# A change to a kernel

A Trainium2 kernel in raw Bass. Each change is traced through the code before it is run; then its result is given, and at the end why.

## The inputs

From the reference program:

~~~python
kernel_name = 'mk_adj_resnorm_d4_adj_r2_2fde83'
~~~

The reference program's inputs, by name, type and shape:

~~~text
x: float32 [16, 512, 128]
adj: float32 [512, 512]
L0_gnn_weight: float32 [128, 128]
L0_gnn_bias: float32 [128]
L1_gnn_w3_w: float32 [128, 256]
L1_gnn_w3_b: float32 [128]
L1_gnn_u3_w: float32 [128, 128]
L1_gnn_u3_b: float32 [128]
L1_gnn_w4_w: float32 [128, 256]
L1_gnn_w4_b: float32 [128]
L1_gnn_w5_w: float32 [128, 256]
L1_gnn_w5_b: float32 [128]
L1_gnn_u5_w: float32 [128, 128]
L1_gnn_u5_b: float32 [128]
L2_gnn_W: float32 [128, 128]
L2_gnn_b: float32 [128]
L3_gnn_W: float32 [2, 128, 128]
L3_gnn_e: float32 [1, 128]
L3_gnn_bias: float32 [128]
~~~

## The kernel

This version passes the check below. Parts that the changes do not touch are left out, as marked.

~~~python
from contextlib import ExitStack
import concourse.bass as bass
from concourse import mybir
P = 128
B, N, D = 16, 512, 128
T = N // P
STEPS = 5
EPS_NORM, EPS_LN = 1e-12, 1e-5
NEG = -9000000000000000.0
LOWEST = -3.0e38
COUNT_CAP = 200.0
F32 = mybir.dt.float32
F32R = mybir.dt.float32r
BF16 = mybir.dt.bfloat16
I32 = mybir.dt.int32
ALU = mybir.AluOpType
ACT = mybir.ActivationFunctionType
L0, L2, L3 = 0, STEPS + 1, STEPS + 2
UNITS = B * (STEPS + 3)
LAST = B * STEPS
BLOCK = 32
BLOCKS = P // BLOCK
AFTER = B * (STEPS + 1)
SWAPPED = [*range(B, LAST), *range(AFTER, AFTER + B)]
LAGS = {"turn": (0, 0, 0, 0), "add": (2, 1, None, None), "stats": (2, 1, 1, 1), "norm": (4, 3, 2, 2), "split": (5, 4, 12, None),
        "cross": (5, None, 10, None), "back": (6, None, 13, None)}
RING = 8
LAST_PROMPT = 10
IN_STEP = 10
SLOTS = UNITS + 1 + LAGS["norm"][3] + 1
def stage(u):
    return u // B
def is_step(u):
    return B <= u < AFTER
def is_inner(u):
    return B <= u < LAST
def turn_lag(u):
    if stage(u) == L0:
        return 2
    if not is_step(u):
        return 1
    k = u - LAST
    return 4 + k // 4 if k <= IN_STEP else k - 5
def lag(what, u):
    if what == "add" and B - 2 <= u < B:
        return 1
    if stage(u) == L0 and what in ("stats", "norm", "split", "cross", "back"):
        return LAGS[what][0] + max(0, u - LAST_PROMPT)
    return LAGS[what][0 if stage(u) == L0 else 1 if is_step(u) else stage(u) - L2 + 2]
NORMED = sorted((u for u in range(UNITS) if not is_inner(u)), key=lambda u: (u + turn_lag(u), -u))
ADDED = [*range(B - 3), B - 2, B - 3, B - 1]
SPLIT = sorted((u for u in NORMED if stage(u) != L3), key=lambda u: u + turn_lag(u) + lag("split", u))
def norms_at(s, what):
    return [u for u in NORMED if lag(what, u) is not None and u + turn_lag(u) + lag(what, u) == s]
def by_dve(n):
    return T // 2 if n <= LAST_PROMPT or is_step(n) and n - LAST >= IN_STEP - 2 else 0
SHARED = [u for u in NORMED if by_dve(u)]
HALVES = (slice(0, T // 2), slice(T // 2, T))
ADJ_AT = 9
BEFORE_AT = 2
OWNER_AT = 4
WEIGHTS_AT = 13
CHOSEN_AT = [B + 10 + 3 * k for k in range(T)]
LATE_AT = [at + 2 for at in CHOSEN_AT]
VALUE_AT = [at + 2 for at in CHOSEN_AT]
SUM_AT = VALUE_AT[-1] + 4
WHOLE_AT = SUM_AT + T + 1
L2_AT = WHOLE_AT + T + 3
assert L2_AT + T <= 4 * B
DIAG_AT = LAST
DIAG_EXP_AT = AFTER + 3
EXP_AT = AFTER + 5
INV_AT = EXP_AT + T
MIX_AT = EXP_AT + T + 1
assert MIX_AT + T <= UNITS - B
DOWN_AT = 1 + LAGS["cross"][2]
OUT_AT = 1 + LAGS["norm"][3]
def turns_at(s):
    found = []
    if s == ADJ_AT:
        found.append(("adj", 0))
    if MIX_AT <= s < MIX_AT + T:
        found.append(("mix", s - MIX_AT))
    found += [("back", u) for u in norms_at(s, "cross") if stage(u) == L0]
    if s == BEFORE_AT:
        found.append(("before", 0))
    if s == OWNER_AT:
        found.append(("owner", 0))
    if WEIGHTS_AT <= s < WEIGHTS_AT + 2:
        found.append(("weights", s - WEIGHTS_AT))
    if s in CHOSEN_AT:
        found.append(("chosen", CHOSEN_AT.index(s)))
    if s in VALUE_AT:
        found.append(("value", VALUE_AT.index(s)))
    found += [("result", u) for u in norms_at(s, "turn") if is_step(u)]
    return found
TURNS = [x for s in range(SLOTS) for x in turns_at(s)]
TURN_NO = {x: i for i, x in enumerate(TURNS)}
SWAP_LAG = 6
Z_BEHIND = 0
def swaps(u):
    return sum(v <= u and v % 2 == u % 2 for v in SWAPPED)
def swap_lag(u):
    return 3 if is_step(u) else DOWN_AT
def read_by_act(turn):
    return turn[0] == "back"
def reads(k):
    return sum(read_by_act(x) == read_by_act(TURNS[k]) for x in TURNS[:k + 1])
def nth(order, u):
    return order.index(u) + 1
def flat(v):
    return v.rearrange("p a n -> p (a n)")
def graph_layers(nc, x, adj, w0, b0, w3, b3, u3, ub3, w4, b4, w5, b5, u5, ub5, w2, b2, wl3, e, bl3, mix_dram, d_dram, swap_dram, out):
    with ExitStack() as ctx:
        def sb(name, shape, dt=F32):
            return ctx.enter_context(nc.sbuf_tensor(name, shape, dt))
        def sem(name):
            return ctx.enter_context(nc.semaphore(name))
        def bank(name):
            return ctx.enter_context(nc.psum_tensor(name, [P, N], F32))
        res = sb("res", [P, B, T, D])
        nat_hi = sb("nat_hi", [P, B, T, D], F32R)
        nat_lo = sb("nat_lo", [P, B, T, D], F32R)
        feat = sb("feat", [P, B, N])
        adj_hi = sb("adj_hi", [P, T, N], F32R)
        adj_lo = sb("adj_lo", [P, T, N], F32R)
        with nc.sbuf_tensor("mix", [P, T, N], F32) as mix:
            pass
        eye_hi = sb("eye_hi", [P, T, N], F32R)
        with nc.sbuf_tensor("chosen", [P, T, N], F32R) as chosen:
            pass
        with ExitStack() as again:
            _, d_cols = (again.enter_context(nc.sbuf_tensor(n, [P, w], F32)) for n, w in (("above_d_cols", (T - 1) * N), ("d_cols", N)))
        eye_lo = sb("eye_lo", [P, T, N], F32R)
        later = sb("later", [P, T, N])
        with nc.sbuf_tensor("rows", [P, T, N], F32) as rows:
            pass
        with nc.sbuf_tensor("share_rows", [P, 2, N], F32) as share_rows:
            pass
        feat_hi, feat_lo, reset_hi, reset_lo = (sb(n, [P, N], F32R) for n in ("feat_hi", "feat_lo", "reset_hi", "reset_lo"))
        agg_hi = sb("agg_hi", [P, 2, N], F32R)
        with nc.sbuf_tensor("agg_all", [P, 2, N], F32) as agg_all:
            pass
        agg_lo = sb("agg_lo", [P, 2, N], F32R)
        gate_r = sb("gate_r", [P, 2, N])
        gate_z = sb("gate_z", [P, 2, N])
        cand = sb("cand", [P, 2, N])
        W_R, W_ZR, W_H, U_GATE, U_CAND = range(5)
        w_hi = sb("w_hi", [P, 5, D], F32R)
        w_lo = sb("w_lo", [P, 5, D], F32R)
        W_L0, W_L2, W_L3, W_SELF = range(4)
        with ExitStack() as again:
            _, owner_hi, owner_lo = (again.enter_context(nc.sbuf_tensor(n, [P, w * P], t))
# ... lines 154 to 159 left out
        ident = sb("ident", [P, P])
        ones = sb("ones", [P, P])
        B_R, B_Z, B_H = range(3)
# ... lines 163 to 174 left out
        SHARE_DIAG, SHARE_REST = range(2)
        shares = sb("shares", [P, 2, T])
        before, upto = (gate_r[:, 1, i:i + 1] for i in range(2))
# ... lines 178 to 194 left out
        turn_ps = [bank(f"turn_ps{i}") for i in range(2)]
# ... lines 196 to 218 left out
        x_hi_made, x_lo_made = sem("x_hi_made"), sem("x_lo_made")
        agg_done, agg_hi_made, agg_lo_made = sem("agg_done"), sem("agg_hi_made"), sem("agg_lo_made")
        gate_done = sem("gate_done")
        z_done, cand_done = sem("z_done"), sem("cand_done")
        feat_hi_made, feat_lo_made = sem("feat_hi_made"), sem("feat_lo_made")
        r_made = sem("r_made")
        reset_made, reset_hi_made, reset_lo_made = sem("reset_made"), sem("reset_hi_made"), sem("reset_lo_made")
        z_made, cand_made = sem("z_made"), sem("cand_made")
        diff_made, move_made, state_made = sem("diff_made"), sem("move_made"), sem("state_made")
        turned = sem("turned")
        weighed = sem("weighed")
        swapped, swap_hi_made, swap_lo_made = sem("swapped"), sem("swap_hi_made"), sem("swap_lo_made")
        swap_out, swap_in = ([sem(f"{n}{i}") for i in range(2)] for n in ("swap_out", "swap_in"))
        turn_read, turn_read_act, rows_read = sem("turn_read"), sem("turn_read_act"), sem("rows_read")
        squared, length_made, shift_made = sem("squared"), sem("length_made"), sem("shift_made")
        seeded, bias_seeded, bits_set = sem("seeded"), sem("bias_seeded"), sem("bits_set")
        half_done, eps_added, last_normed = sem("half_done"), sem("eps_added"), sem("last_normed")
        mean_negated = sem("mean_negated")
        statted, aggregated = sem("statted"), sem("aggregated")
        rstd_made = sem("rstd_made")
        normed, normed_act = sem("normed"), sem("normed_act")
        split_hi_made, split_lo_made = sem("split_hi_made"), sem("split_lo_made")
        l2_hi_made, mix_hi_made = sem("l2_hi_made"), sem("mix_hi_made")
        def sums(n):
            return res[:, n % B, :, :] if n < AFTER else layer_ps[n % 4][:, :].rearrange("p (t d) -> p t d", t=T)
        def last_sums():
            one, two = layer_ps[(UNITS - 1) % 4], agg_ps[UNITS % 2]
            return [ps[:, :].rearrange("p (t d) -> p t d", t=T)[:, part, :] for ps, part in zip((one, two), HALVES)]
        def wait_normed(eng, u):
            if by_dve(u):
                eng.wait_ge(normed, nth(SHARED, u))
            if by_dve(u) < T:
                eng.wait_ge(normed_act, nth(NORMED, u))
        block = ctx.enter_context(nc.Block())
        @block.sync
        def _(sp):
            def col(v):
                return v.rearrange("(d o) -> d o", o=1)
            def row(v):
                return v.rearrange("(o d) -> o d", o=1)
            def load_x(b):
                sp.dma_start(res[:, b, :, :], x[b].rearrange("(p t) d -> p t d", t=T)).then_inc(x_in[b], 16)
            for t in range(T):
                if t == T // 2:
# ... lines 263 to 279 left out
            sp.dma_start(e_last[:, :], e[0:1, P - 1:P].to_broadcast([P, 1])).then_inc(param_in, 16)
            for b in range(5, B):
                load_x(b)
            sp.wait_ge(eye_lo_made, T)
            sp.dma_start(adj_hi[:, :, :].bitcast(F32), eye_hi[:, :, :].bitcast(F32)).then_inc(adj_copied, 16)
            sp.dma_start(adj_lo[:, :, :].bitcast(F32), eye_lo[:, :, :].bitcast(F32)).then_inc(adj_copied, 16)
            cells = mix_dram.rearrange("n m -> (n m)")[0:N * N:N + 1].rearrange("(p t) -> p t", t=T)
            def swap(u):
                sp.wait_ge(swapped, nth(SWAPPED, u))
                sp.dma_start(swap_dram[u % B], cand[:, u % 2, :]).then_inc(swap_out[u % 2], 16)
            def swap_back(u):
                sp.wait_ge(swap_out[u % 2], 16 * swaps(u))
                if swaps(u) > 1:
                    sp.wait_ge(swap_in[u % 2], 16 * BLOCKS * (swaps(u) - 1))
                if u >= AFTER:
                    sp.wait_ge(turn_read, reads(TURN_NO["result", u - B]))
                blocks = swap_dram[u % B].rearrange("(a i) (k q d) -> a q i k d", a=BLOCKS, q=BLOCKS, k=T)
                for j in range(BLOCKS):
                    part = slice(j * BLOCK, (j + 1) * BLOCK)
                    if u < AFTER:
                        to = nat_lo[part, u % B, :, :].rearrange("i k (a d) -> i k a d", a=BLOCKS).bitcast(F32)
                        sp.dma_start(to, blocks[:, j].rearrange("a i k d -> i k a d")).then_inc(swap_in[u % 2], 16)
                    else:
                        to = feat[part, u % B, :].rearrange("d (k q i) -> d k q i", k=T, q=BLOCKS)
                        rows_of = swap_dram[u % B].rearrange("(q d) (k a i) -> a d k q i", q=BLOCKS, k=T, a=BLOCKS)
                        sp.dma_start(to, rows_of[j]).then_inc(swap_in[u % 2], 16)
            def slot(s):
                for u in SWAPPED:
                    if u + swap_lag(u) == s:
                        swap(u)
                for u in SWAPPED:
                    if u + swap_lag(u) + 1 == s:
                        swap_back(u)
                if s - 1 in VALUE_AT:
                    k = VALUE_AT.index(s - 1)
                    sp.wait_ge(max_made, k + 1)
                    sp.dma_start(mix_dram.rearrange("(p t) m -> p t m", t=T)[:, k, :], mix[:, k, :]).then_inc(mix_stored, 16)
                k = s - LATE_AT[-1] - 1
                if 0 <= k < T:
                    sp.wait_ge(late_added, T)
                    if k:
                        sp.wait_ge(rows_again, 16 * k)
                    sp.dma_start(later[:, k, :], adj.rearrange("(p t) m -> t p m", t=T)[k]).then_inc(rows_again, 16)
                if s == LATE_AT[-1] + 1:
                    sp.dma_start(w_all[:, W_SELF, :], wl3[0]).then_inc(last_in, 16)
                    sp.dma_start(w_all[:, W_L3, :], wl3[1]).then_inc(last_in, 16)
                if s == SUM_AT + 2:
                    sp.wait_ge(const_made, consts)
                    sp.wait_ge(mix_stored, 16 * T)
                    sp.dma_start(diag[:, :], cells, allow_slow_non_contiguous=True).then_inc(diag_in, 16)
                if s == WHOLE_AT + 3:
                    sp.wait_ge(d_stored, 16)
                    sp.wait_ge(turned, TURN_NO["value", T - 1] + 1)
                    sp.dma_start(d_cols[:, :], d_dram[0:1, :].to_broadcast([P, N])).then_inc(d_cols_in, 16)
                if s == L2_AT:
                    sp.wait_ge(diag_in, 16)
                    sp.dma_start(cells, lowest[:, :], allow_slow_non_contiguous=True).then_inc(diag_cut, 16)
                k = s - L2_AT - T
                if 0 <= k < T:
                    sp.wait_ge(diag_cut, 16)
                    sp.wait_ge(l2_lo_made, T)
                    sp.dma_start(later[:, k, :], mix_dram.rearrange("(p t) m -> t p m", t=T)[k]).then_inc(mix_loaded, 16)
                if s == INV_AT + 1:
                    sp.wait_ge(mix_loaded, 16 * T)
                    sp.wait_ge(shares_made, 2)
                    sp.dma_start(mix_dram[0:2].rearrange("a (t p) -> p a t", p=P), shares[:, :, :],
                                 allow_slow_non_contiguous=True).then_inc(shares_stored, 16)
                if s == INV_AT + 3:
                    sp.wait_ge(shares_stored, 16)
                    sp.wait_ge(gate_done, AFTER)
                    sp.wait_ge(cand_done, AFTER - B)
                    sp.dma_start(share_rows[:, :, :], mix_dram[0:2, :].rearrange("(o a) n -> o a n", o=1)
                                 .to_broadcast([P, 2, N])).then_inc(share_rows_in, 16)
                u = s - OUT_AT
                if UNITS - B <= u < UNITS - 1:
                    wait_normed(sp, u)
                    sp.dma_start(out[u % B].rearrange("(p t) d -> p t d", t=T), res[:, u % B, :, :]).then_inc(stored, 16)
            for s in range(SLOTS):
                slot(s)
            sp.wait_ge(last_normed, 1)
            sp.dma_start(out[B - 1].rearrange("(p t) d -> p t d", t=T), res[:, B - 1, :, :]).then_inc(stored, 16)
            sp.wait_ge(stored, 16 * B)
        PARAMS = 15 * 16
        @block.scalar
        def _(act):
            act.wait_ge(const_made, consts)
            act.activation(exp_sum[:, 0:1], neg[:, :], ACT.Sigmoid)
            for t in range(T):
                if t == 1:
                    act.wait_ge(x_in[0], 16)
                    act.activation(nat_hi[:, 0, :, :], res[:, 0, :, :], ACT.Copy).then_inc(x_hi_made, 1)
                act.wait_ge(eye_turned, t + 1)
                act.activation(eye_hi[:, :, t * P:(t + 1) * P], prep_ps[t][:, :].rearrange("p (k i) -> p k i", k=T),
                               ACT.Copy).then_inc(eye_hi_made, 1)
            for b in range(1, 3):
                act.wait_ge(x_in[b], 16)
                act.activation(nat_hi[:, b, :, :], res[:, b, :, :], ACT.Copy).then_inc(x_hi_made, 1)
            def norm(n, first, end):
                i = NORMED.index(n)
                act.wait_ge(rstd_made, i + 1)
                act.wait_ge(shift_made, i + 1)
                summed = sums(n)
                for t in range(first, end):
                    last = act.activation(res[:, n % B, t, :], summed[:, t, :], ACT.Identity,
                                          scale=rstd[:, i % RING, t:t + 1], bias=shift[:, i % RING, t:t + 1])
                if end == T:
                    last.then_inc(normed_act, 1)
            def slot(s):
                u = s - 2
                if is_step(u):
                    act.wait_ge(z_done, u - B + 1)
                    if u >= B + 2:
                        act.wait_ge(move_made, u - B - 1)
                    act.activation(gate_z[:, u % 2, :], gate_ps[u % 2][:, :], ACT.Sigmoid,
                                   bias=bias[:, B_Z:B_Z + 1]).then_inc(z_made, 1)
                for n in norms_at(s, "split"):
                    if stage(n) != L3:
                        wait_normed(act, n)
                        act.activation(nat_hi[:, n % B, :, :], res[:, n % B, :, :], ACT.Copy).then_inc(split_hi_made, 1)
                for n in norms_at(s, "back"):
                    if stage(n) == L0:
                        k = TURN_NO["back", n]
                        act.wait_ge(turned, k + 1)
                        act.activation(feat[:, n, :], turn_ps[k % 2][:, :], ACT.Copy).then_inc(turn_read_act, 1)
                for n in norms_at(s, "norm"):
                    if stage(n) == L0:
                        norm(n, by_dve(n), T)
                if s < UNITS - B:
                    act.wait_ge(agg_done, s + 1)
                    if s >= 2:
                        act.wait_ge(gate_done, s - 1)
                    act.activation((agg_hi if is_step(s) else agg_all)[:, s % 2, :], agg_ps[s % 2][:, :],
                                   ACT.Copy).then_inc(agg_hi_made, 1)
                k = s - MIX_AT
                if 0 <= k < T:
                    n = TURN_NO["mix", k]
                    act.wait_ge(turned, n + 1)
                    act.wait_ge(agg_done, AFTER)
                    act.activation(adj_hi[:, k, :], turn_ps[n % 2][:, :], ACT.Copy).then_inc(mix_hi_made, 1)
                if s == DIAG_EXP_AT:
                    act.wait_ge(diag_less_max, 1)
# ... lines 421 to 433 left out
                    if is_step(u - 2):
                        act.wait_ge(reset_lo_made, u - 2 - B + 1)
                    act.activation(gate_r[:, u % 2, :], gate_ps[u % 2][:, :], ACT.Sigmoid,
                                   bias=bias[:, B_R:B_R + 1]).then_inc(r_made, 1)
                if is_step(s):
                    if s == B:
                        act.wait_ge(turned, TURN_NO["adj", 0] + 1)
                    if s > B:
                        act.wait_ge(gate_done, s)
                    act.wait_ge(turn_read_act, min(s - B + 1, B) if s < 2 * B else B)
                    if s >= 2 * B:
                        act.wait_ge(state_made, s - 2 * B + 1)
                    act.activation(feat_hi[:, :], feat[:, s % B, :], ACT.Copy).then_inc(feat_hi_made, 1)
                for n in norms_at(s, "norm"):
                    if by_dve(n) == 0 and B <= n < UNITS - 1:
                        norm(n, 0, T // 2)
                u = s - 1
                if is_step(u):
                    act.wait_ge(reset_made, u - B + 1)
                    if u > B:
                        act.wait_ge(cand_done, u - B)
                    act.activation(reset_hi[:, :], gate_r[:, u % 2, :], ACT.Copy).then_inc(reset_hi_made, 1)
                u = s - SWAP_LAG
                if is_inner(u):
                    act.wait_ge(swap_in[u % 2], 16 * BLOCKS * swaps(u))
                    act.activation(flat(nat_hi[:, u % B, :, :]), flat(nat_lo[:, u % B, :, :]).bitcast(F32),
                                   ACT.Copy).then_inc(swap_hi_made, 1)
                for n in norms_at(s, "norm"):
                    if stage(n) != L0 and n < UNITS - 1:
# ... lines 463 to 469 left out
                if s < B:
# ... lines 471 to 473 left out
                    if s >= 4:
                        act.wait_ge(rows_read, nth(ADDED, s - 4))
                    act.activation(layer_ps[s % 4][:, :].rearrange("p (t d) -> p t d", t=T),
                                   bias_rows[:, C_L0:C_L0 + 1, :].to_broadcast([P, T, D]), ACT.Copy).then_inc(bias_seeded, 1)
                if s + 3 < B:
                    act.wait_ge(x_in[s + 3], 16)
                    act.activation(nat_hi[:, s + 3, :, :], res[:, s + 3, :, :], ACT.Copy).then_inc(x_hi_made, 1)
                if s == ADJ_AT:
                    n = TURN_NO["adj", 0]
                    act.wait_ge(turned, n + 1)
                    act.wait_ge(adj_copied, 32)
                    for k in range(T):
# ... lines 486 to 526 left out
        def _(pool):
            steps = [0]
            def link(ins):
                steps[0] += 1
                ins.then_inc(chain_pool, 1)
                pool.wait_ge(chain_pool, steps[0])
# ... lines 533 to 543 left out
            pool.iota(kcol_int[:, :], [[1, 1]], base=1, channel_multiplier=1).then_inc(const_made, 1)
            pool.wait_ge(const_made, consts)
            def slot(s):
                u = s - SWAP_LAG - 1
                if is_inner(u):
                    pool.wait_ge(swap_hi_made, u - B + 1)
                    pool.wait_ge(agg_hi_made, s + 1)
                    pool.tensor_tensor(flat(nat_lo[:, u % B, :, :]), flat(nat_lo[:, u % B, :, :]).bitcast(F32),
                                       flat(nat_hi[:, u % B, :, :]).bitcast(F32), ALU.subtract).then_inc(swap_lo_made, 1)
                for n in norms_at(s, "back"):
                    if stage(n) == L2:
                        pool.wait_ge(share_rows_in, 16)
                        pool.wait_ge(swap_in[n % 2], 16 * BLOCKS * swaps(n))
                        if s < UNITS:
                            pool.wait_ge(agg_done, s + 1)
                        pool.tensor_tensor(feat[:, n % B, :], feat[:, n % B, :], share_rows[:, SHARE_DIAG, :],
                                           ALU.mult).then_inc(weighed, 1)
                if s == 2:
                    pool.wait_ge(param_in, PARAMS)
                    for i, at in enumerate((RAW_W4, RAW_W3, RAW_W5)):
                        link(pool.tensor_tensor(folded[:, i, :], raw[:, at:at + D], raw[:, at + D:at + 2 * D], ALU.add))
                    for i, a, b in ((B_R, 1, 3), (B_Z, 0, 3), (B_H, 2, 4)):
                        pool.tensor_tensor(bias[:, i:i + 1], bias_raw[:, a:a + 1], bias_raw[:, b:b + 1], ALU.add)
                    pool.tensor_tensor(folded[:, 1, :], folded[:, 1, :], folded[:, 0, :], ALU.subtract).then_inc(folded_made, 1)
                for n in norms_at(s, "turn"):
                    if stage(n) == L0:
                        r = length[:, n % 4, :]
                        pool.wait_ge(squared, T * (n + 1))
                        link(pool.tensor_scalar(r, r, EPS_NORM ** 2, None, ALU.max))
                        pool.tensor_tensor(r, r, half[:, :], ALU.pow).then_inc(length_made, 1)
                for n in norms_at(s, "stats"):
                    i = NORMED.index(n)
                    if n >= UNITS - 2:
                        pool.wait_ge(eps_added, n - UNITS + 3)
                        pool.tensor_tensor(rstd[:, i % RING, :], mean_var[:, i % RING, :, 1], half[:, :],
                                           ALU.pow).then_inc(rstd_made, 1)
                        if n == UNITS - 2:
                            pool.wait_ge(mean_negated, 1)
                            pool.wait_ge(rstd_made, i + 1)
                            pool.tensor_tensor(shift[:, i % RING, :], shift[:, i % RING, :], rstd[:, i % RING, :],
                                               ALU.mult).then_inc(shift_made, 1)
                        continue
                    pool.wait_ge(aggregated, i + 1)
                    r = mean_var[:, i % RING, :, 1]
                    back = shift[:, i % RING, :]
                    link(pool.tensor_scalar(back, mean_var[:, i % RING, :, 0], -1.0, None, ALU.mult))
                    link(pool.tensor_scalar(r, r, EPS_LN, None, ALU.add))
                    pool.tensor_tensor(rstd[:, i % RING, :], r, half[:, :], ALU.pow).then_inc(rstd_made, 1)
                    pool.wait_ge(rstd_made, i + 1)
                    pool.tensor_tensor(back, back, rstd[:, i % RING, :], ALU.mult).then_inc(shift_made, 1)
                if s == SUM_AT + T:
                    pool.wait_ge(row_sum_made, T)
                    link(pool.tensor_scalar(row_sum[:, :], row_sum[:, :], 1.0, None, ALU.add))
                    pool.tensor_tensor(row_d[:, :], row_sum[:, :], half[:, :], ALU.pow).then_inc(row_d_made, 1)
                if s == DIAG_AT:
                    pool.wait_ge(max_made, T)
                    pool.wait_ge(diag_in, 16)
                    pool.tensor_tensor(diag[:, :], diag[:, :], row_max[:, :], ALU.add).then_inc(diag_less_max, 1)
# ... lines 602 to 604 left out
        def _(dve):
            steps = [0]
            def link(ins):
                steps[0] += 1
                ins.then_inc(chain_dve, 1)
                dve.wait_ge(chain_dve, steps[0])
            def last_norm(i):
# ... lines 612 to 630 left out
                dve.tensor_tensor(res[:, B - 1, :, :], res[:, B - 1, :, :],
                                  rstd[:, i % RING, :, None].to_broadcast([P, T, D]), ALU.mult).then_inc(last_normed, 1)
            def x_lo(b):
                dve.wait_ge(x_hi_made, b + 1)
                dve.tensor_tensor(nat_lo[:, b, :, :], res[:, b, :, :], nat_hi[:, b, :, :].bitcast(F32),
                                  ALU.subtract).then_inc(x_lo_made, 1)
            dve.memset(zeros[:, :].bitcast(F32), 0.0).then_inc(zeros_made, 1)
            def mask_rows(t):
                dve.wait_ge(adj_in[t], 16)
                dve.tensor_scalar(mask[:, t * N:(t + 1) * N], rows[:, t, :], 0.0, None, ALU.is_gt).then_inc(mask_made, 1)
            for t in range(T):
# ... lines 642 to 647 left out
                dve.tensor_tensor(eye_lo[:, :, cols], prep_ps[t][:, :].rearrange("p (k i) -> p k i", k=T),
                                  eye_hi[:, :, cols].bitcast(F32), ALU.subtract).then_inc(eye_lo_made, 1)
            x_lo(1)
            x_lo(2)
            mask_rows(2)
            mask_rows(3)
            def slot(s):
                def turn_of(*key):
                    dve.wait_ge(turned, TURN_NO[key] + 1)
                    return turn_ps[TURN_NO[key] % 2]
                for n in norms_at(s, "cross"):
                    if stage(n) == L2:
                        wait_normed(dve, n)
                        if n - 2 >= AFTER:
                            dve.wait_ge(swap_out[n % 2], 16 * swaps(n - 2))
                        dve.transpose(cand[:, n % 2, :], flat(res[:, n % B, :, :])).then_inc(swapped, 1)
                if s == BEFORE_AT + 1:
                    link(dve.tensor_copy(kk, kk_int))
                    link(dve.tensor_copy(kcol[:, :], kcol_int[:, :]))
                    dve.tensor_copy(before[:, :], turn_of("before", 0)[:, 0:1]).then_inc(turn_read, 1)
                    dve.wait_ge(turn_read, reads(TURN_NO["before", 0]))
                    link(dve.tensor_tensor(upto[:, :], before[:, :], count[:, T * N - 1:T * N], ALU.add))
                    link(dve.tensor_scalar(owner, kk, before[:, 0:1], None, ALU.is_gt))
# ... lines 671 to 676 left out
                if s == OWNER_AT + 1:
# ... lines 678 to 680 left out
                    dve.scalar_tensor_tensor(out=owner_lo[:, :], in0=ps, scalar=e_col[:, 0:1],
                                             in1=owner_hi[:, :].bitcast(F32), op0=ALU.mult,
                                             op1=ALU.subtract).then_inc(turn_read, 1)
                k = s - WEIGHTS_AT - 1
                if 0 <= k < 2:
# ... lines 686 to 689 left out
                    dve.tensor_tensor(w_lo[:, w, :], ps[:, 0:cols].rearrange("p (a d) -> p a d", d=D),
                                      w_hi[:, w, :].bitcast(F32), ALU.subtract).then_inc(turn_read, 1)
                if s - 1 in CHOSEN_AT:
                    k = CHOSEN_AT.index(s - 1)
                    dve.tensor_scalar(chosen[:, k, :], turn_of("chosen", k)[:, :], kcol[:, 0:1], None,
                                      ALU.is_equal).then_inc(turn_read, 1)
                if s - 1 in VALUE_AT:
                    k = VALUE_AT.index(s - 1)
                    dve.wait_ge(late_added, k + 1)
                    dve.tensor_tensor_reduce(out=mix[:, k, :], in0=mix[:, k, :], in1=turn_of("value", k)[:, :],
                                             scale=1.0, scalar=LOWEST, op0=ALU.add, op1=ALU.max,
                                             accum_out=row_max[:, k:k + 1]).then_inc(turn_read, 1)
                    dve.wait_ge(turn_read, reads(TURN_NO["value", k]))
                    dve.tensor_scalar(row_max[:, k:k + 1], row_max[:, k:k + 1], -1.0, None, ALU.mult).then_inc(max_made, 1)
# ... lines 704 to 768 left out
                if is_step(s):
                    dve.wait_ge(feat_hi_made, s - B + 1)
                    dve.tensor_tensor(feat_lo[:, :], feat[:, s % B, :], feat_hi[:, :].bitcast(F32),
                                      ALU.subtract).then_inc(feat_lo_made, 1)
                u = s - 1
                if is_step(u):
                    dve.wait_ge(reset_hi_made, u - B + 1)
                    dve.tensor_tensor(reset_lo[:, :], gate_r[:, u % 2, :], reset_hi[:, :].bitcast(F32),
                                      ALU.subtract).then_inc(reset_lo_made, 1)
                u = s - 2
                if is_step(u):
# ... lines 780 to 782 left out
                for n in norms_at(s, "stats"):
# ... lines 784 to 787 left out
                    if is_step(n):
                        dve.wait_ge(turn_read, reads(TURN_NO["result", n]))
                    elif n < B:
                        dve.wait_ge(rows_read, nth(ADDED, n))
                    else:
                        dve.wait_ge(gate_done, n + 1)
# ... lines 794 to 797 left out
                    for t in range(T):
                        last = dve.bn_aggr(mean_var[:, i % RING, t, :], stats[:, i % 4, t, :])
                    last.then_inc(aggregated, 1)
                    if n == UNITS - 2:
                        mean, var = (mean_var[:, i % RING, :, j] for j in range(2))
                        dve.wait_ge(aggregated, i + 1)
                        dve.tensor_scalar(var, var, EPS_LN, None, ALU.add).then_inc(eps_added, 1)
                        dve.tensor_scalar(shift[:, i % RING, :], mean, -1.0, None, ALU.mult).then_inc(mean_negated, 1)
                for n in norms_at(s, "split"):
                    if stage(n) != L3:
                        dve.wait_ge(split_hi_made, nth(SPLIT, n))
                        dve.tensor_tensor(nat_lo[:, n % B, :, :], res[:, n % B, :, :],
                                          nat_hi[:, n % B, :, :].bitcast(F32), ALU.subtract).then_inc(split_lo_made, 1)
                k = s - MIX_AT
                if 0 <= k < T:
                    dve.wait_ge(mix_hi_made, k + 1)
                    dve.tensor_tensor(adj_lo[:, k, :], turn_ps[TURN_NO["mix", k] % 2][:, :],
                                      adj_hi[:, k, :].bitcast(F32), ALU.subtract).then_inc(turn_read, 1)
                if s + 3 < B:
                    x_lo(s + 3)
                if s == ADJ_AT:
                    dve.wait_ge(adj_hi_made, 1)
                    for k in range(T):
                        own = slice(k * P, (k + 1) * P)
                        last = dve.tensor_tensor(adj_lo[:, k, own], turn_ps[TURN_NO["adj", 0] % 2][:, own],
                                                 adj_hi[:, k, own].bitcast(F32), ALU.subtract)
                    last.then_inc(turn_read, 1)
                if s == 0:
                    dve.wait_ge(const_made, consts)
                    dve.wait_ge(mask_made, T)
                    dve.tensor_tensor_scan(count, mask, cap[:, 0:1].to_broadcast([P, T * N]), 0.0, ALU.add,
                                           ALU.min).then_inc(counted, 1)
                if s in LATE_AT:
                    k = LATE_AT.index(s)
# ... lines 832 to 838 left out
                if 0 <= k < T:
# ... lines 840 to 843 left out
                    dve.wait_ge(l2_whole, 2 * k + 1)
                    dve.tensor_tensor(later[:, k, own], later[:, k, own], ident[:, :], ALU.add).then_inc(l2_whole, 1)
                k = s - L2_AT
                if 0 <= k < T:
                    dve.wait_ge(l2_hi_made, k + 1)
                    dve.scalar_tensor_tensor(out=eye_lo[:, k, :], in0=later[:, k, :],
                                             scalar=row_d[:, k:k + 1], in1=eye_hi[:, k, :].bitcast(F32), op0=ALU.mult,
                                             op1=ALU.subtract).then_inc(l2_lo_made, 1)
                k = s - L2_AT + 1
                if 0 <= k < T:
# ... lines 854 to 875 left out
        def _(pe):
# ... lines 877 to 882 left out
            def turn_rows(to, m, k):
                for t in range(T):
                    last = pe.transpose(to[:, t * P:(t + 1) * P], m[:, t, k:k + T * (P - 1) + 1:T], ident[:, :])
                return last
            def turn_chunk(t):
                pe.wait_ge(adj_in[t], 16)
                for k in range(T):
                    block = prep_ps[t][:, k * P:(k + 1) * P]
                    last = pe.transpose(block, rows[:, t, k:k + T * (P - 1) + 1:T], ident[:, :])
                    if k == t:
                        last = pe.matmul(block, ident[:, :], ident[:, :], start=False, stop=True,
                                         skip_group_check=True)
                last.then_inc(eye_turned, 1)
            def first_sums(half, part):
                cols = slice(half * (N // 2), (half + 1) * (N // 2))
                x, m = (nat_lo if part == 1 else nat_hi), (eye_lo if part == 2 else eye_hi)
                for k in range(T):
                    last = pe.matmul(agg_ps[0][:, cols], x[:, 0, k, :], m[:, k, cols], start=part == 0 and k == 0,
                                     stop=part == 2 and k == T - 1)
                return last
# ... lines 903 to 918 left out
            def product(ps, w, hi, lo, start, stop, lo_made=None, count=0):
                pe.matmul(ps, w_hi[:, w, :], hi, start=start, stop=False, skip_group_check=True)
                pe.matmul(ps, w_lo[:, w, :], hi, start=False, stop=False, skip_group_check=True)
                if lo_made is not None:
                    pe.wait_ge(lo_made, count)
                return pe.matmul(ps, w_hi[:, w, :], lo, start=False, stop=stop, skip_group_check=True)
            def by_rows(ps, m, w, stop):
                for t in range(T):
                    last = pe.matmul(ps[:, t * P:(t + 1) * P], m[:, t * P:(t + 1) * P], w_all[:, w, :], start=False,
                                     stop=stop, skip_group_check=True)
                return last
# ... lines 930 to 961 left out
            def candidate(u):
                if u >= B + 2:
                    pe.wait_ge(cand_made, u - 2 - B + 1)
                else:
                    pe.wait_ge(rows_read, nth(ADDED, u - 2))
                product(cand_ps[u % 2][:, :], W_H, agg_hi[:, u % 2, :], agg_lo[:, u % 2, :], True, False)
            def update_gate(u):
                pe.wait_ge(r_made, u - B + 1)
                product(gate_ps[u % 2][:, :], W_ZR, agg_hi[:, u % 2, :], agg_lo[:, u % 2, :], False,
                        True).then_inc(z_done, 1)
            def slot(s):
                if 0 < s < UNITS:
                    if s < B:
                        pe.wait_ge(x_lo_made, s + 1)
                    elif 2 * B <= s < AFTER:
                        pe.wait_ge(swap_lo_made, s - 2 * B + 1)
                    else:
                        pe.wait_ge(split_lo_made, nth(SPLIT, s - B))
                    if is_step(s - 2):
                        pe.wait_ge(agg_lo_made, s - 2 - B + 1)
                    elif s >= 2:
                        pe.wait_ge(agg_hi_made, s - 1)
                    if s == B:
                        pe.wait_ge(turn_read, reads(TURN_NO["adj", 0]))
                    if s == AFTER:
                        pe.wait_ge(l2_lo_made, T)
                    m_hi, m_lo = (adj_hi, adj_lo) if is_step(s) or stage(s) == L3 else (eye_hi, eye_lo)
                    b, ps = s % B, agg_ps[s % 2][:, :]
                    for k in range(T):
                        if s == AFTER + B:
                            pe.wait_ge(turn_read, reads(TURN_NO["mix", k]))
                        pe.matmul(ps, nat_hi[:, b, k, :], m_hi[:, k, :], start=(k == 0), stop=False)
                        pe.matmul(ps, nat_hi[:, b, k, :], m_lo[:, k, :], start=False, stop=False)
                        last = pe.matmul(ps, nat_lo[:, b, k, :], m_hi[:, k, :], start=False, stop=(k == T - 1))
                        if k == Z_BEHIND and is_step(s - 2):
                            update_gate(s - 2)
                    last.then_inc(agg_done, 1)
                u = s - 2
                if is_step(u):
# ... lines 1001 to 1006 left out
                if is_step(u):
                    if is_step(u - 2):
                        pe.wait_ge(z_made, u - 2 - B + 1)
                    else:
                        pe.wait_ge(rows_read, nth(ADDED, u - 4))
                    if u == B:
                        pe.wait_ge(turn_read, reads(TURN_NO["weights", 1]))
                    pe.wait_ge(feat_hi_made, u - B + 1)
                    product(gate, U_GATE, feat_hi[:, :], feat_lo[:, :], True, False, feat_lo_made, u - B + 1)
                    pe.wait_ge(agg_hi_made, u + 1)
                    product(gate, W_R, *parts, False, True, agg_lo_made, u - B + 1).then_inc(gate_done, 1)
                    if u >= B + 2:
                        candidate(u)
                elif 0 <= u < UNITS:
                    layer(u)
                for kind, i in turns_at(s):
                    k = TURN_NO[kind, i]
                    to = turn_ps[k % 2]
                    if k >= 2:
                        if read_by_act(TURNS[k - 2]):
                            pe.wait_ge(turn_read_act, reads(k - 2))
                        if k - 1 > sum(map(read_by_act, TURNS[:k - 1])):
                            pe.wait_ge(turn_read, sum(not read_by_act(x) for x in TURNS[:k - 1]))
                    if kind == "result":
                        pe.wait_ge(state_made, i - B + 1)
                        for t in range(T):
                            last = pe.transpose(to[:, t * P:(t + 1) * P], feat[:, i % B, t * P:(t + 1) * P], ident[:, :])
                    elif kind == "back":
                        wait_normed(pe, i)
                        for t in range(T):
                            last = pe.transpose(to[:, t * P:(t + 1) * P], res[:, i % B, t, :], ident[:, :])
                    elif kind == "adj":
                        for k in range(T):
                            last = pe.transpose(to[:, k * P:(k + 1) * P], rows[:, k, k:k + T * (P - 1) + 1:T], ident[:, :])
                    elif kind == "mix":
                        pe.wait_ge(exp_made, T)
                        last = turn_rows(to, later, i)
                    elif kind == "before":
                        pe.wait_ge(counted, 1)
                        last = pe.matmul(to[:, 0:1], tri, count[:, T * N - 1:T * N], start=True, stop=True)
# ... lines 1047 to 1060 left out
                    elif kind == "value":
                        pe.wait_ge(turn_read, reads(TURN_NO["chosen", i]))
                        pe.matmul(to[:, :], owner_hi[:, :], chosen[:, i, :], start=True, stop=False)
                        last = pe.matmul(to[:, :], owner_lo[:, :], chosen[:, i, :], start=False, stop=True)
                    last.then_inc(turned, 1)
                u = s - 1
                if B <= u < B + 2:
# ... lines 1068 to 1070 left out
_INS = ['x', 'adj', 'L0_gnn_weight', 'L0_gnn_bias', 'L1_gnn_w3_w', 'L1_gnn_w3_b', 'L1_gnn_u3_w', 'L1_gnn_u3_b',
        'L1_gnn_w4_w', 'L1_gnn_w4_b', 'L1_gnn_w5_w', 'L1_gnn_w5_b', 'L1_gnn_u5_w', 'L1_gnn_u5_b', 'L2_gnn_W',
        'L2_gnn_b', 'L3_gnn_W', 'L3_gnn_e', 'L3_gnn_bias']
def kernel(**inputs):
# ... lines 1075 to 1079 left out
    for name in _INS:
        a = np.ascontiguousarray(inputs[name])
        arrays[f"in_{name}"] = a
        args.append(nc.dram_tensor(f"in_{name}", a.shape, mybir.dt.from_np(a.dtype), kind="ExternalInput").ap())
    args.append(nc.dram_tensor("mix_rows", (N, N), F32, kind="Internal").ap())
    args.append(nc.dram_tensor("d_cols_row", (1, N), F32, kind="Internal").ap())
    args.append(nc.dram_tensor("state_blocks", (B, P, N), F32, kind="Internal").ap())
    args.append(nc.dram_tensor("out", (B, N, D), F32, kind="ExternalOutput").ap())
# ... lines 1088 to 1091 left out
~~~

## The check

Each version is built for the chip and then run in the instruction-level simulator with its race detector on. The run must end, and the outputs must be finite and agree with the reference within bounds. A version can fail by a data race, a semaphore race, a deadlock, NaN or inf, wrong values, a read of memory that it has not written, or a refusal by the build. The simulator fills memory that was never written with NaN and refuses most reads of bytes that still belong to an earlier tile.

## Change 1, to the kernel above

~~~diff
--- before.py
+++ after.py
@@ -81,7 +81,6 @@
         found.append(("adj", 0))
     if MIX_AT <= s < MIX_AT + T:
         found.append(("mix", s - MIX_AT))
-    found += [("back", u) for u in norms_at(s, "cross") if stage(u) == L0]
     if s == BEFORE_AT:
         found.append(("before", 0))
     if s == OWNER_AT:
@@ -102,10 +101,9 @@
     return sum(v <= u and v % 2 == u % 2 for v in SWAPPED)
 def swap_lag(u):
     return 3 if is_step(u) else DOWN_AT
-def read_by_act(turn):
-    return turn[0] == "back"
 def reads(k):
-    return sum(read_by_act(x) == read_by_act(TURNS[k]) for x in TURNS[:k + 1])
+    return k + 1
+STAGED_HIGH = 8
 def nth(order, u):
     return order.index(u) + 1
 def flat(v):
@@ -131,6 +129,8 @@
             pass
         with ExitStack() as again:
             _, d_cols = (again.enter_context(nc.sbuf_tensor(n, [P, w], F32)) for n, w in (("above_d_cols", (T - 1) * N), ("d_cols", N)))
+        with nc.sbuf_tensor("late_staged", [P, 2, N], F32) as late_staged:
+            pass
         eye_lo = sb("eye_lo", [P, T, N], F32R)
         later = sb("later", [P, T, N])
         with nc.sbuf_tensor("rows", [P, T, N], F32) as rows:
@@ -138,6 +138,8 @@
         with nc.sbuf_tensor("share_rows", [P, 2, N], F32) as share_rows:
             pass
         feat_hi, feat_lo, reset_hi, reset_lo = (sb(n, [P, N], F32R) for n in ("feat_hi", "feat_lo", "reset_hi", "reset_lo"))
+        with nc.sbuf_tensor("early_staged", [P, 2, N], F32) as early_staged:
+            pass
         agg_hi = sb("agg_hi", [P, 2, N], F32R)
         with nc.sbuf_tensor("agg_all", [P, 2, N], F32) as agg_all:
             pass
@@ -229,7 +231,9 @@
         weighed = sem("weighed")
         swapped, swap_hi_made, swap_lo_made = sem("swapped"), sem("swap_hi_made"), sem("swap_lo_made")
         swap_out, swap_in = ([sem(f"{n}{i}") for i in range(2)] for n in ("swap_out", "swap_in"))
-        turn_read, turn_read_act, rows_read = sem("turn_read"), sem("turn_read_act"), sem("rows_read")
+        turn_read, rows_read = sem("turn_read"), sem("rows_read")
+        back_swapped, x_low_made, back_low_made = sem("back_swapped"), sem("x_low_made"), sem("back_low_made")
+        back_out, back_in = ([sem(f"{n}{i}") for i in range(2)] for n in ("back_out", "back_in"))
         squared, length_made, shift_made = sem("squared"), sem("length_made"), sem("shift_made")
         seeded, bias_seeded, bits_set = sem("seeded"), sem("bias_seeded"), sem("bits_set")
         half_done, eps_added, last_normed = sem("half_done"), sem("eps_added"), sem("last_normed")
@@ -239,6 +243,8 @@
         normed, normed_act = sem("normed"), sem("normed_act")
         split_hi_made, split_lo_made = sem("split_hi_made"), sem("split_lo_made")
         l2_hi_made, mix_hi_made = sem("l2_hi_made"), sem("mix_hi_made")
+        def staged(n):
+            return (early_staged if n <= STAGED_HIGH else late_staged)[:, n % 2, :]
         def sums(n):
             return res[:, n % B, :, :] if n < AFTER else layer_ps[n % 4][:, :].rearrange("p (t d) -> p t d", t=T)
         def last_sums():
@@ -286,6 +292,8 @@
             cells = mix_dram.rearrange("n m -> (n m)")[0:N * N:N + 1].rearrange("(p t) -> p t", t=T)
             def swap(u):
                 sp.wait_ge(swapped, nth(SWAPPED, u))
+                if u < 2 * B:
+                    sp.wait_ge(back_in[u % 2], 16 * BLOCKS * ((u - B) // 2 + 1))
                 sp.dma_start(swap_dram[u % B], cand[:, u % 2, :]).then_inc(swap_out[u % 2], 16)
             def swap_back(u):
                 sp.wait_ge(swap_out[u % 2], 16 * swaps(u))
@@ -303,7 +311,24 @@
                         to = feat[part, u % B, :].rearrange("d (k q i) -> d k q i", k=T, q=BLOCKS)
                         rows_of = swap_dram[u % B].rearrange("(q d) (k a i) -> a d k q i", q=BLOCKS, k=T, a=BLOCKS)
                         sp.dma_start(to, rows_of[j]).then_inc(swap_in[u % 2], 16)
+            def back(n):
+                sp.wait_ge(back_swapped, n + 1)
+                sp.dma_start(swap_dram[n], staged(n)).then_inc(back_out[n % 2], 16)
+            def back_to_rows(n):
+                sp.wait_ge(back_out[n % 2], 16 * (n // 2 + 1))
+                if n >= 2:
+                    sp.wait_ge(back_in[n % 2], 16 * BLOCKS * (n // 2))
+                rows_of = swap_dram[n].rearrange("(q d) (k a i) -> a d k q i", q=BLOCKS, k=T, a=BLOCKS)
+                for j in range(BLOCKS):
+                    to = feat[j * BLOCK:(j + 1) * BLOCK, n, :].rearrange("d (k q i) -> d k q i", k=T, q=BLOCKS)
+                    sp.dma_start(to, rows_of[j]).then_inc(back_in[n % 2], 16)
             def slot(s):
+                for n in norms_at(s, "cross"):
+                    if stage(n) == L0:
+                        back(n)
+                for n in norms_at(s - 1, "cross"):
+                    if stage(n) == L0:
+                        back_to_rows(n)
                 for u in SWAPPED:
                     if u + swap_lag(u) == s:
                         swap(u)
@@ -396,11 +421,6 @@
                     if stage(n) != L3:
                         wait_normed(act, n)
                         act.activation(nat_hi[:, n % B, :, :], res[:, n % B, :, :], ACT.Copy).then_inc(split_hi_made, 1)
-                for n in norms_at(s, "back"):
-                    if stage(n) == L0:
-                        k = TURN_NO["back", n]
-                        act.wait_ge(turned, k + 1)
-                        act.activation(feat[:, n, :], turn_ps[k % 2][:, :], ACT.Copy).then_inc(turn_read_act, 1)
                 for n in norms_at(s, "norm"):
                     if stage(n) == L0:
                         norm(n, by_dve(n), T)
@@ -408,6 +428,8 @@
                     act.wait_ge(agg_done, s + 1)
                     if s >= 2:
                         act.wait_ge(gate_done, s - 1)
+                    if B <= s < B + 2:
+                        act.wait_ge(back_out[s % 2], 16 * (STAGED_HIGH // 2 + 1 - s % 2))
                     act.activation((agg_hi if is_step(s) else agg_all)[:, s % 2, :], agg_ps[s % 2][:, :],
                                    ACT.Copy).then_inc(agg_hi_made, 1)
                 k = s - MIX_AT
@@ -440,7 +462,8 @@
                         act.wait_ge(turned, TURN_NO["adj", 0] + 1)
                     if s > B:
                         act.wait_ge(gate_done, s)
-                    act.wait_ge(turn_read_act, min(s - B + 1, B) if s < 2 * B else B)
+                    if s < 2 * B:
+                        act.wait_ge(back_in[s % 2], 16 * BLOCKS * ((s - B) // 2 + 1))
                     if s >= 2 * B:
                         act.wait_ge(state_made, s - 2 * B + 1)
                     act.activation(feat_hi[:, :], feat[:, s % B, :], ACT.Copy).then_inc(feat_hi_made, 1)
@@ -550,6 +573,15 @@
                     pool.wait_ge(agg_hi_made, s + 1)
                     pool.tensor_tensor(flat(nat_lo[:, u % B, :, :]), flat(nat_lo[:, u % B, :, :]).bitcast(F32),
                                        flat(nat_hi[:, u % B, :, :]).bitcast(F32), ALU.subtract).then_inc(swap_lo_made, 1)
+                if s + 2 < B and s:
+                    pool.wait_ge(x_hi_made, s + 3)
+                    pool.tensor_tensor(flat(nat_lo[:, s + 2, :, :]), flat(res[:, s + 2, :, :]),
+                                       flat(nat_hi[:, s + 2, :, :]).bitcast(F32), ALU.subtract).then_inc(x_low_made, 1)
+                for n in norms_at(s - 1, "split"):
+                    if stage(n) == L0:
+                        pool.wait_ge(split_hi_made, nth(SPLIT, n))
+                        pool.tensor_tensor(flat(nat_lo[:, n, :, :]), flat(res[:, n, :, :]),
+                                           flat(nat_hi[:, n, :, :]).bitcast(F32), ALU.subtract).then_inc(back_low_made, 1)
                 for n in norms_at(s, "back"):
                     if stage(n) == L2:
                         pool.wait_ge(share_rows_in, 16)
@@ -656,6 +688,13 @@
                     dve.wait_ge(turned, TURN_NO[key] + 1)
                     return turn_ps[TURN_NO[key] % 2]
                 for n in norms_at(s, "cross"):
+                    if stage(n) == L0:
+                        wait_normed(dve, n)
+                        if n >= 2:
+                            dve.wait_ge(back_out[n % 2], 16 * (n // 2))
+                        if n == STAGED_HIGH + 1:
+                            dve.wait_ge(agg_done, B)
+                        dve.transpose(staged(n), flat(res[:, n, :, :])).then_inc(back_swapped, 1)
                     if stage(n) == L2:
                         wait_normed(dve, n)
                         if n - 2 >= AFTER:
@@ -804,7 +843,7 @@
                         dve.tensor_scalar(var, var, EPS_LN, None, ALU.add).then_inc(eps_added, 1)
                         dve.tensor_scalar(shift[:, i % RING, :], mean, -1.0, None, ALU.mult).then_inc(mean_negated, 1)
                 for n in norms_at(s, "split"):
-                    if stage(n) != L3:
+                    if stage(n) not in (L0, L3):
                         dve.wait_ge(split_hi_made, nth(SPLIT, n))
                         dve.tensor_tensor(nat_lo[:, n % B, :, :], res[:, n % B, :, :],
                                           nat_hi[:, n % B, :, :].bitcast(F32), ALU.subtract).then_inc(split_lo_made, 1)
@@ -813,8 +852,6 @@
                     dve.wait_ge(mix_hi_made, k + 1)
                     dve.tensor_tensor(adj_lo[:, k, :], turn_ps[TURN_NO["mix", k] % 2][:, :],
                                       adj_hi[:, k, :].bitcast(F32), ALU.subtract).then_inc(turn_read, 1)
-                if s + 3 < B:
-                    x_lo(s + 3)
                 if s == ADJ_AT:
                     dve.wait_ge(adj_hi_made, 1)
                     for k in range(T):
@@ -971,12 +1008,16 @@
                         True).then_inc(z_done, 1)
             def slot(s):
                 if 0 < s < UNITS:
-                    if s < B:
+                    if s < 3:
                         pe.wait_ge(x_lo_made, s + 1)
+                    elif s < B:
+                        pe.wait_ge(x_low_made, s - 2)
+                    elif s < 2 * B:
+                        pe.wait_ge(back_low_made, s - B + 1)
                     elif 2 * B <= s < AFTER:
                         pe.wait_ge(swap_lo_made, s - 2 * B + 1)
                     else:
-                        pe.wait_ge(split_lo_made, nth(SPLIT, s - B))
+                        pe.wait_ge(split_lo_made, nth(SPLIT, s - B) - B)
                     if is_step(s - 2):
                         pe.wait_ge(agg_lo_made, s - 2 - B + 1)
                     elif s >= 2:
@@ -1023,18 +1064,11 @@
                     k = TURN_NO[kind, i]
                     to = turn_ps[k % 2]
                     if k >= 2:
-                        if read_by_act(TURNS[k - 2]):
-                            pe.wait_ge(turn_read_act, reads(k - 2))
-                        if k - 1 > sum(map(read_by_act, TURNS[:k - 1])):
-                            pe.wait_ge(turn_read, sum(not read_by_act(x) for x in TURNS[:k - 1]))
+                        pe.wait_ge(turn_read, reads(k - 2))
                     if kind == "result":
                         pe.wait_ge(state_made, i - B + 1)
                         for t in range(T):
                             last = pe.transpose(to[:, t * P:(t + 1) * P], feat[:, i % B, t * P:(t + 1) * P], ident[:, :])
-                    elif kind == "back":
-                        wait_normed(pe, i)
-                        for t in range(T):
-                            last = pe.transpose(to[:, t * P:(t + 1) * P], res[:, i % B, t, :], ident[:, :])
                     elif kind == "adj":
                         for k in range(T):
                             last = pe.transpose(to[:, k * P:(k + 1) * P], rows[:, k, k:k + T * (P - 1) + 1:T], ident[:, :])
~~~

### Trace

1. Hunks in order.
- `turns_at` loses the "back" turns; `TURN_NO` is renumbered.
- `reads(k)` becomes `k + 1`; `STAGED_HIGH = 8`.
- `late_staged` and `early_staged`, [P, 2, N] F32, each opened and closed just before a kept tensor.
- `turn_read_act` goes; `back_swapped`, `x_low_made`, `back_low_made`, `back_out[2]`, `back_in[2]` arrive.
- `staged(n)` picks a buffer and half `n % 2`.
- SP: `swap` waits on `back_in`; `back` and `back_to_rows` move `staged(n)` through `swap_dram[n]` into `feat`.
- ACT: the copy into `feat` goes; waits on `back_out`, `back_in`.
- Pool: two subtractions into `nat_lo`.
- DVE: a transpose into `staged(n)`; the L0 low split and the in-slot `x_lo` go.
- PE: new waits before aggregation; turn-bank wait simplified; "back" transposes go.

2. Aliases. A tensor closed by `pass` frees its bytes and the next allocation takes them, as `rows` and `share_rows` are written here. `late_staged` (4096 B per partition) lies on `eye_lo[:, 0:2, :]`. `early_staged` lies on `agg_hi`. Neither adds space.

3. Slots for L0 unit n. `turn_lag` is 2, `LAST_PROMPT` is 10, extra e = max(0, n − 10). Norm at n+6+e, split and cross at n+7+e. Cross slots: n=0: 7, n=8: 15, n=9: 16, n=10: 17, n=11: 19, n=15: 27. `back(n)` sits in the cross slot, `back_to_rows(n)` one later, the Pool low split one later than ACT's split.

4. Does `early_staged` collide with `agg_hi`? ACT writes `agg_hi` only when `is_step(s)`, first at s=16; below that it writes `agg_all`, which lies on `agg_lo`. At s=16: `back_out[0] >= 16*(4+1-0) = 80`, five even stores (n=0..8). At s=17: 64, four odd stores (1, 3, 5, 7). Can a later store fill those counts? Store n=10 needs `back_swapped` 11, and DVE issues that transpose only after `back_out[0] >= 16*(10//2) = 80`. Store 9 likewise follows `back_out[1] >= 64`. Both thresholds are exact.

5. Does `late_staged` collide with `eye_lo`? First write is n=9, behind `dve.wait_ge(agg_done, B)`, which covers the aggregations s<16 that read `eye_lo`. The SP copy `eye_lo` to `adj_lo` is awaited by ACT (`adj_copied, 32`, slot 9), and `wait_normed(dve, 9)` waits on ACT's slot-15 norm. `eye_lo` is rewritten at `L2_AT`: CHOSEN 26..35, VALUE ..37, SUM 41, WHOLE 46, L2_AT 53. That write follows `l2_hi_made` from ACT, which has passed `back_in` waits for all n by slot 31. The alias is ordered at both ends.

6. DMA semaphores. `back_to_rows(n)` waits `back_out >= 16*(n//2+1)`: n=0: 16, n=7: 64, n=15: 128. The next store on that semaphore, n+2, is issued later on SP, so the count is exact. `back_in` gains 64 per n; `n >= 2` waits `64*(n//2)` before issuing. ACT at s=16 waits `back_in[0] >= 64`, s=23 waits `back_in[1] >= 256`, s=31 waits 512. Group n+2 starts only after SP has seen group n whole, which meets the rule in the Trainium skill, "DMA: Bandwidth & Descriptors", that only the full count of in-flight DMAs means landed data. `swap(u)` reuses `swap_dram[u-16]` after the same count.

7. Layout. The Trainium skill, "VectorE: DVE Perf Modes", says the DVE transpose works in 32×32 blocks. With res[p=32q+d', t*128+32a+i'], staged[32q+r, t*128+32a+c] = res[32q+c, t, 32a+r]. `rows_of[j]` reads row (q d), column (k, a=j, i) = res[32q+i, k, 32j+d], written to feat[32j+d, k*128+32q+i]. So feat[feature, k*128+p] = res[p, k, feature], which is what `pe.transpose(to[:, t*P:...], res[:, i, t, :])` gave. Operands are SBUF F32 to SBUF F32; the last DMA dim is 32 contiguous floats.

8. Pool input low part. `s + 2 < B and s` gives s=1..13, b=3..15; `x_hi_made >= s+3 = b+1`, ACT makes b at slot b−3. `x_low_made` reaches b−2; PE at s waits `s - 2` (s=3: 1, s=15: 13). DVE keeps b=1, 2 for s<3. All operands are SBUF, so Pool may touch them, and the output stays F32R with an F32 bitcast input. Is `res[:, b]` overwritten before Pool reads it? Its first rewrite comes after aggregation b, which waits on `x_low_made`.

9. Pool L0 split. `SPLIT` keys n+7+e rise from 7 to 27; the next members are last-step units at u ≥ 80. So `nth(SPLIT, n) = n+1`, `back_low_made` reaches n+1, PE at s=16+n waits `s - B + 1`. DVE's `split_lo_made` loses 16 increments and PE subtracts B. Pool overwrites `nat_lo[:, n]` after PE's read at slot n, since `split_hi_made` follows the norm of n.

10. Is there a wait cycle? New producer slot against consumer slot, n=15: transpose DVE 27, rows SP 28, ACT use 31, Pool 28, PE 31, `swap(31)` SP 34. n=0: 7, 8, 16. DVE slot 16 waits `agg_done >= 16`, PE slot 15. DVE's `back_out` wait for n needs SP's `back(n-2)`, two or more slots earlier. On SP slot 27, `back(15)` precedes `swap(24)` (DVE slot ≤27) and `swap_back(23)`; DVE's slot-27 transpose needs ACT's norm at slot 26. ACT's `swap_in` wait at s needs SP slot s−2. In Pool, `agg_hi_made >= s+1` (s≥23) needs PE slot s, which needs `back_low_made` from Pool slot n+8+e < n+16. All waits point backwards.

11. Turn banks. New order: before (slot 2, k=0), owner (4), adj (9), weights (13, 14), chosen/value (26..37), results, mix. All are counted on `turn_read` by DVE in turn order, so `reads(k) = k+1` equals the old DVE count. The old second wait counted non-back turns in `TURNS[:k-1]`, which is now k−1 = `reads(k-2)`. ACT's reads of adj and mix precede DVE's (`adj_hi_made`, `mix_hi_made`). Turn k−2 is read in time: adj (slot 9) needs the "before" read, DVE slot 3; chosen1 (29) needs chosen0's read at 27; value1 (31) needs value0's read at 29.

12. Removed waits. `turn_read_act` is replaced by `back_in` at s<32; for s≥32 `state_made` remains. `wait_normed(pe, i)` only guarded the removed transposes. DVE's read of `res[:, n]` precedes ACT's `feat_hi` at 16+n and so any later write. DVE's `feat` reads follow `feat_hi_made`. The `layer` body, the "add" block and lines 1047 to 1060 are left out, so a use of `read_by_act` or of bank bits there cannot be traced.

13. Weighing. No printed line gives a fault: counts are exact, the layout matches, no wait points forward. The riskiest new access is the transpose into `late_staged` over `eye_lo`, closed by `dve.wait_ge(agg_done, B)` and the `adj_copied` chain; next is `agg_hi` over `early_staged`, closed by the `back_out` wait at s=16, 17. The remaining risk is a race through orderings in unprinted lines. The forecast is a pass.

Verdict before the run: it passes the check (chance of passing: 66 in 100).

### Result

The version passed the check. It also gave the right result on a Trainium2 chip.

## Why change 1 passed

A near version failed with a data race:

~~~text
RaceCondition: Single-core race (core 0)
WRITE(agg_hi) without proper synchronization with prior op READ(early_staged) that updates back_out0 to 80, but this WRITE only waited on back_out0 >= 64. The prior op is SDMA packets on HWDGE queue of SP (qSPDynamicHW) engines 0,1,2,3,4,5,6,7,8,9,10,11,12,13,14,15 (#75 on engine 0).
Prior Instruction I-149 :  SP DMACopy wait:S[back_swapped]>=9 out=[dt.float32@state_blocks_set+524288:[[512, 128], [1, 512]]] in=[dt.float32@early_staged_set:[[1024, 128], [1, 512]]] queue=qSPDynamicHW mode=Copy oob_is_err=True cce_op=AluOpType.bypass single_packet=False ant_dge_precooked=True  update:S[back_out0]+=16
[cut]
~~~

From that version to this one:

~~~diff
--- before.py
+++ after.py
@@ -429,4 +429,6 @@
                     if s >= 2:
                         act.wait_ge(gate_done, s - 1)
+                    if B <= s < B + 2:
+                        act.wait_ge(back_out[s % 2], 16 * (STAGED_HIGH // 2 + 1 - s % 2))
                     act.activation((agg_hi if is_step(s) else agg_all)[:, s % 2, :], agg_ps[s % 2][:, :],
                                    ACT.Copy).then_inc(agg_hi_made, 1)
@@ -842,5 +844,5 @@
                         dve.tensor_scalar(shift[:, i % RING, :], mean, -1.0, None, ALU.mult).then_inc(mean_negated, 1)
                 for n in norms_at(s, "split"):
-                    if is_step(n):
+                    if stage(n) not in (L0, L3):
                         dve.wait_ge(split_hi_made, nth(SPLIT, n))
                         dve.tensor_tensor(nat_lo[:, n % B, :, :], res[:, n % B, :, :],
~~~

The weak place is `early_staged`, closed just before `agg_hi = sb(...)` and so sharing its bytes; the message confirms this by pairing the two names. The read, I-149, waits `back_swapped>=9`, so it is `back(8)`, the fifth even store (n = 0, 2, 4, 6, 8), which takes `back_out0` to 80. The write is ACT's first copy into half 0 of `agg_hi`, at s = 16: the repair puts a wait on `back_out` directly before that copy, and the race is gone. Its waits `agg_done` and `gate_done` do not cover that DMA, and the message grants it only 64, likely inherited from DVE's `back_out[n % 2] >= 16 * (n // 2)` at n = 8.

The added `act.wait_ge(back_out[s % 2], 16 * (STAGED_HIGH // 2 + 1 - s % 2))` demands 80 at s = 16 and 64 at s = 17 (n = 1, 3, 5, 7). Stores 10 and 9 cannot fill those counts, because their transposes wait for the same values first.

The second hunk is a separate repair that the message does not report. With `if is_step(n)` DVE skips the low split of the L2 units, and no other printed line makes the `split_lo_made` counts above 16 that PE waits for at s = 111 and s ≥ 113. It does not touch `agg_hi` or `early_staged`.

The rule comes from the message and agrees with the Trainium skill, "DMA: Bandwidth & Descriptors": of a DMA's own semaphore counts, only the full one shows that it is done. The original kernel had no `early_staged`, so `agg_hi` needed no such wait. The chip run of this version gave the right result; the near version on the chip is not run.

The trace in hindsight. Step 4 decided it; 80 and 64 recount correctly, and the 80 matches the message. The message's 64 is a different count: it is the short wait on `back_out0`, while the 64 of step 4 is the full count on `back_out[1]`.

Step 5's "The alias is ordered at both ends" skips a tenant. `chosen` is also closed before `eye_lo`, so the bytes of `late_staged` are next written at DVE slots 27 (`chosen[:, 0, :]`) and 30, not at 53. Stores 14 and 15 are issued in SP slots 25 and 27. The printed waits on their full counts before those writes are SP's own in `back_to_rows`; no printed DVE wait names them. Step 13 repeats the omission when it calls the transpose into `late_staged` closed. The detector reported no race there; the ordering likely runs through left-out lines.

Step 5 (`l2_hi_made` from ACT) and step 10 ("DVE slot ≤27") rested on left-out lines. The pass settles step 12's doubt about a leftover `read_by_act`.

To carry over. When a change stages data in a tensor closed before another allocation, list every tensor that shares those bytes. For each later writer, find what orders it behind the last DMA that reads the staged data, such as a wait on that DMA's full semaphore count.
